# A change to a kernel

A Trainium2 kernel in Tile. Each change is traced through the code before it is run; then its result is given, and at the end why.

## The inputs

From the reference program:

~~~python
kernel_name = 'mk_macaron_d1_jaxref_r4_2dcbd9'
~~~

The reference program's inputs, by name, type and shape:

~~~text
L0_attn_x: float32 [8, 512, 512]
L0_attn_Wq: float32 [512, 1024]
L0_attn_Wk: float32 [512, 256]
L0_attn_Wv: float32 [512, 128]
L0_attn_Wo: float32 [512, 512]
L0_attn_lq1: float32 [16, 32]
L0_attn_lq2: float32 [16, 32]
L0_attn_lk1: float32 [16, 32]
L0_attn_lk2: float32 [16, 32]
L0_attn_rms_w: float32 [32]
L0_ffn_router_w: float32 [512, 16]
L0_ffn_router_b: float32 [16]
L0_ffn_expert_w: float32 [512, 512]
L0_ffn_expert_b: float32 [512]
~~~

## The kernel

This version passes the check below. Parts that the changes do not touch are left out, as marked.

~~~python
from contextlib import ExitStack
import concourse.bass as bass
import concourse.tile as tile
from concourse import mybir
from concourse._compat import with_exitstack
from concourse.masks import make_identity
F32 = mybir.dt.float32
I32 = mybir.dt.int32
AF = mybir.ActivationFunctionType
ALU = mybir.AluOpType
AX = mybir.AxisListType
PSUM = bass.MemoryType.PSUM
P = 128
B, S, E = 8, 512, 512
NT = B * S // P
TPB = S // P
EC = E // P
H, KVH, D = 16, 4, 32
R = H // KVH
NEXP = 16
TOPK = B * S // NEXP
LAM_INIT = 0.8 - 0.6 * 1.0
LN_EPS = 1e-5
RMS_EPS = 1e-8
BIG = 1e30
C_COSQ, C_SINQ, C_COSK, C_SINK = 0, S, 2 * S, 3 * S
C_SWAP = 4 * S
C_BLK = C_SWAP + P
C_LOW = C_BLK + P
C_SEG = C_LOW + P
C_ALL = C_SEG + B
@with_exitstack
def macaron_kernel(
    ctx: ExitStack,
    tc: tile.TileContext,
    x: bass.AP,
    wq: bass.AP,
    wk: bass.AP,
    wv: bass.AP,
    wo: bass.AP,
    lq1: bass.AP,
    lq2: bass.AP,
    lk1: bass.AP,
    lk2: bass.AP,
    rms_w: bass.AP,
    router_w: bass.AP,
    router_b: bass.AP,
    expert_w: bass.AP,
    expert_b: bass.AP,
    consts: bass.AP,
    out: bass.AP,
):
    nc = tc.nc
    xt = x.rearrange("b (i p) e -> b p i e", p=P)
    outt = out.rearrange("b (i p) e -> b p i e", p=P)
    keep = ctx.enter_context(tc.tile_pool(name="keep", bufs=1))
# ... lines 57 to 105 stand in the diff
    neglam = keep.tile([P, H], F32, name="neglam")
    with tc.tile_pool(name="prep", bufs=1) as prep:
        sums = []
        for n, (a, c) in enumerate(((lq1, lk1), (lq2, lk2))):
            ta = prep.tile([P, H, D], F32, name=f"lqt{n}", tag=f"lqt{n}")
            tb = prep.tile([P, H, D], F32, name=f"lkt{n}", tag=f"lkt{n}")
            nc.gpsimd.dma_start(ta, a.partition_broadcast(P))
            nc.gpsimd.dma_start(tb, c.partition_broadcast(P))
            nc.vector.tensor_mul(ta, ta, tb)
            s = prep.tile([P, H], F32, name=f"lsum{n}", tag=f"lsum{n}")
            nc.vector.tensor_reduce(s, ta, AX.X, ALU.add)
            nc.scalar.activation(s, s, AF.Exp)
            sums.append(s)
# ... lines 119 to 125 stand in the diff
            st = pool.tile([P, 6], F32, name=f"st_{tag}_{i}", tag="st")
            nc.vector.bn_stats(st, x_sb[b][:, i, :])
            nc.vector.bn_aggr(mv[:, i, :], st)
        rstd = pool.tile([P, TPB], F32, name=f"rstd_{tag}", tag="rstd")
        nc.scalar.activation(rstd, mv[:, :, 1], AF.Sqrt, bias=ln_eps)
        nc.vector.reciprocal(rstd, rstd)
        return mv, rstd
    def ffn(f: int, last: bool):
        with tc.tile_pool(name=f"ffn_y{f}", bufs=1) as yp, tc.tile_pool(
            name=f"ffn_w{f}", bufs=2
# ... lines 136 to 141 stand in the diff
                mv, rstd = layernorm_stats(wp, b, f"f{f}_{b}")
                for i in range(TPB):
                    n = b * TPB + i
                    xn = wp.tile([P, E], F32, name=f"xn{f}_{n}", tag="xn")
                    nc.vector.tensor_scalar(
                        xn, x_sb[b][:, i, :], mv[:, i, 0:1], rstd[:, i : i + 1],
                        ALU.subtract, ALU.mult,
                    )
                    tp = pt.tile([P, EC, P], F32, name=f"tp{f}_{n}", tag="tp")
                    for c in range(EC):
                        nc.tensor.transpose(tp[:, c, :], xn[:, c * P : (c + 1) * P], ident)
                    xnT = wp.tile([P, EC, P], F32, name=f"xnT{f}_{n}", tag="xnT")
                    nc.scalar.copy(xnT, tp)
                    yps = py.tile([P, E], F32, name=f"yps{f}_{n}", tag="yps")
                    for c in range(EC):
                        nc.tensor.matmul(
                            lg[:, n, :], xnT[:, c, :], rw_sb[:, c, :],
                            start=(c == 0), stop=(c == EC - 1),
                        )
                    for c in range(EC):
                        nc.tensor.matmul(
                            yps, xnT[:, c, :], we_sb[:, c, :],
                            start=(c == 0), stop=(c == EC - 1),
                        )
                    nc.vector.tensor_add(y_sb[b][:, i, :], yps, eb_sb)
            l_sb = yp.tile([P, NT, NEXP], F32, name=f"l{f}", tag="l")
            nc.vector.tensor_tensor(
                l_sb, lg, rb_sb.unsqueeze(1).to_broadcast([P, NT, NEXP]), ALU.add
            )
            mx = yp.tile([P, NT], F32, name=f"mx{f}", tag="mx")
            nc.vector.tensor_reduce(mx, l_sb, AX.X, ALU.max)
            nc.vector.tensor_tensor(
                l_sb, l_sb, mx.unsqueeze(2).to_broadcast([P, NT, NEXP]), ALU.subtract
            )
            nc.scalar.activation(l_sb, l_sb, AF.Exp)
            sm = yp.tile([P, NT], F32, name=f"sm{f}", tag="sm")
            nc.vector.tensor_reduce(sm, l_sb, AX.X, ALU.add)
            nc.vector.reciprocal(sm, sm)
            pr = yp.tile([P, TPB, B, NEXP], F32, name=f"pr{f}", tag="pr")
            nc.vector.tensor_tensor(
                pr.rearrange("p i b n -> p b i n"),
                l_sb.rearrange("p (b i) n -> p b i n", i=TPB),
                sm.rearrange("p (b i) -> p b i", i=TPB).unsqueeze(3).to_broadcast(
                    [P, B, TPB, NEXP]
                ),
                ALU.mult,
            )
            tp = pt.tile([P, TPB, P], F32, name=f"tps{f}", tag="tp")
            for i in range(TPB):
                nc.tensor.transpose(
                    tp[:, i, :], pr[:, i].rearrange("p b n -> p (b n)"), ident
                )
            st = yp.tile([P, S], F32, name=f"sT{f}", tag="sT")
            nc.vector.tensor_copy(st, tp.rearrange("p i t -> p (i t)"))
            thr = yp.tile([P, 1], I32, name=f"thr{f}", tag="thr")
            nc.vector.memset(thr, 0)
            gt = yp.tile([P, S], F32, name=f"gt{f}", tag="gt")
            for bit in range(29, -1, -1):
                cand = wp.tile([P, 1], I32, name=f"cand{f}_{bit}", tag="cand")
                nc.vector.tensor_scalar(cand, thr, 1 << bit, None, ALU.bitwise_or)
                cnt = wp.tile([P, 1], F32, name=f"cnt{f}_{bit}", tag="cnt")
                nc.vector.tensor_scalar(
                    gt, st, cand.bitcast(F32), None, ALU.is_ge, ALU.add, accum_out=cnt
                )
                tot = p1.tile([P, 1], F32, name=f"tot{f}_{bit}", tag="tot")
                nc.tensor.matmul(tot, blk, cnt, start=True, stop=True)
                ge = wp.tile([P, 1], I32, name=f"ge{f}_{bit}", tag="ge")
                nc.vector.tensor_scalar(ge, tot, TOPK - 0.5, None, ALU.is_ge)
                nc.vector.scalar_tensor_tensor(
                    thr, ge, bit, thr, ALU.logical_shift_left, ALU.bitwise_or
                )
            tf = thr.bitcast(F32)
            cg = yp.tile([P, 1], F32, name=f"cg{f}", tag="cg")
            ce = yp.tile([P, 1], F32, name=f"ce{f}", tag="ce")
            eq = yp.tile([P, S], F32, name=f"eq{f}", tag="eq")
            nc.vector.tensor_scalar(gt, st, tf, None, ALU.is_gt, ALU.add, accum_out=cg)
            nc.vector.tensor_scalar(eq, st, tf, None, ALU.is_equal, ALU.add, accum_out=ce)
            tot = p1.tile([P, 1], F32, name=f"tote{f}", tag="tot")
            nc.tensor.matmul(tot, blk, cg, start=True, stop=False)
            nc.tensor.matmul(tot, low, ce, start=False, stop=True)
            need = yp.tile([P, 1], F32, name=f"need{f}", tag="need")
            nc.vector.tensor_scalar(need, tot, -1.0, float(TOPK), ALU.mult, ALU.add)
            rank = yp.tile([P, S], F32, name=f"rank{f}", tag="rank")
            nc.vector.tensor_tensor_scan(rank, eq, eq, 0.0, ALU.add, ALU.max)
            nc.vector.scalar_tensor_tensor(eq, rank, need, eq, ALU.is_le, ALU.mult)
            nc.vector.tensor_add(gt, gt, eq)
            nc.vector.tensor_mul(gt, gt, st)
            cps = p1.tile([P, TPB, B], F32, name=f"cps{f}", tag="tot")
            for i in range(TPB):
                nc.tensor.matmul(
                    cps[:, i, :], gt[:, i * P : (i + 1) * P], seg, start=True, stop=True
                )
            wt = yp.tile([P, TPB, B], F32, name=f"wt{f}", tag="wt")
            nc.vector.tensor_scalar(wt, cps, 0.5, None, ALU.mult)
            for b in range(B):
                for i in range(TPB):
                    nc.vector.scalar_tensor_tensor(
                        x_sb[b][:, i, :], y_sb[b][:, i, :], wt[:, i, b : b + 1],
                        x_sb[b][:, i, :], ALU.mult, ALU.add,
                    )
                if last:
# ... lines 243 to 453 stand in the diff
_OUT = ((B, S, E), "float32")
def _constants():
    import numpy as np
    c = np.zeros((P, C_ALL), np.float32)
    p = np.arange(P)
    theta = (1.0 / np.float32(10000.0) ** (np.arange(0, 2 * D, 2, dtype=np.float32) / np.float32(2 * D))).astype(np.float32)
    ang = np.arange(S, dtype=np.float32)[None, :] * theta[(p % (2 * D)) // 2][:, None]
    cos, sin = np.cos(ang), np.sin(ang)
    sin = np.where(p % 2 == 0, -1.0, 1.0)[:, None].astype(np.float32) * sin
    neg = np.float32(-1.0 / np.sqrt(D))
    c[:, C_COSQ : C_COSQ + S], c[:, C_SINQ : C_SINQ + S] = neg * cos, neg * sin
    c[:, C_COSK : C_COSK + S], c[:, C_SINK : C_SINK + S] = cos, sin
    c[p, C_SWAP + (p ^ 1)] = 1.0
    same = p[:, None] % NEXP == p[None, :] % NEXP
    c[:, C_BLK : C_BLK + P] = same
    c[:, C_LOW : C_LOW + P] = same & (p[:, None] // NEXP < p[None, :] // NEXP)
    c[p, C_SEG + p // NEXP] = 1.0
    return c
def kernel(**inputs):
    import numpy as np
    import concourse.bacc as bacc
    from concourse.bass_utils import run_bass_kernel_spmd
    a = {n: np.asarray(v) for n, v in inputs.items()}
    wq = a["L0_attn_Wq"].reshape(E, 2, 2, R, 2 * D).transpose(0, 1, 3, 2, 4).reshape(E, 2 * H * D)
    wo = a["L0_attn_Wo"].reshape(KVH, R, D, E).transpose(1, 0, 2, 3).reshape(E, E)
    arrays = {
        "x": a["L0_attn_x"],
        "wq": wq,
        "wk": a["L0_attn_Wk"],
        "wv": a["L0_attn_Wv"],
        "wo": wo,
        "lq1": a["L0_attn_lq1"],
        "lq2": a["L0_attn_lq2"],
        "lk1": a["L0_attn_lk1"],
        "lk2": a["L0_attn_lk2"],
        "rms_w": a["L0_attn_rms_w"],
        "router_w": a["L0_ffn_router_w"],
        "router_b": a["L0_ffn_router_b"],
        "expert_w": a["L0_ffn_expert_w"],
        "expert_b": a["L0_ffn_expert_b"],
        "consts": _constants(),
    }
    arrays = {f"in_{n}_dram": np.ascontiguousarray(v) for n, v in arrays.items()}
    nc = bacc.Bacc("TRN2", target_bir_lowering=False, num_devices=1)
    args = [
        nc.dram_tensor(n, v.shape, mybir.dt.from_np(v.dtype), kind="ExternalInput").ap()
        for n, v in arrays.items()
    ]
    args.append(
# ... lines 503 to 508 left out
~~~

## The check

Each version is built for the chip and then run in the instruction-level simulator with its race detector on. The run must end, and the outputs must be finite and agree with the reference within bounds. A version can fail by a data race, a semaphore race, a deadlock, NaN or inf, wrong values, a read of memory that it has not written, or a refusal by the build. The simulator fills memory that was never written with NaN and refuses most reads of bytes that still belong to an earlier tile. Tile gives a tile its slot at its first write; tiles of one tag take their slots in the order in which the code first writes them, while other ready work may be reordered; a deadlock over slots is found when the kernel is built.

## Change 1, to the kernel above

~~~diff
--- before.py
+++ after.py
@@ -57,49 +57,46 @@
     x_sb = [keep.tile([P, TPB, E], F32, name=f"x{b}", tag=f"x{b}") for b in range(B)]
     for b in range(B):
         (nc.sync if b % 2 == 0 else nc.scalar).dma_start(x_sb[b], xt[b])
-    we_sb = keep.tile([P, EC, E], F32, name="we_sb")
     rw_sb = keep.tile([P, EC, NEXP], F32, name="rw_sb")
-    eb_sb = keep.tile([P, E], F32, name="eb_sb")
     rb_sb = keep.tile([P, NEXP], F32, name="rb_sb")
     nc.gpsimd.dma_start(rw_sb, router_w.rearrange("(c p) n -> p c n", p=P))
-    nc.gpsimd.dma_start(we_sb, expert_w.rearrange("(c p) n -> p c n", p=P))
-    nc.gpsimd.dma_start(eb_sb, expert_b.partition_broadcast(P))
     nc.gpsimd.dma_start(rb_sb, router_b.partition_broadcast(P))
-    cst = keep.tile([P, C_ALL], F32, name="cst")
-    nc.gpsimd.dma_start(cst, consts)
-    cosq, sinq = cst[:, C_COSQ : C_COSQ + S], cst[:, C_SINQ : C_SINQ + S]
-    cosk, sink = cst[:, C_COSK : C_COSK + S], cst[:, C_SINK : C_SINK + S]
-    swap = cst[:, C_SWAP : C_SWAP + P]
-    blk = cst[:, C_BLK : C_BLK + P]
-    low = cst[:, C_LOW : C_LOW + P]
-    seg = cst[:, C_SEG : C_SEG + B]
+    cst = keep.tile([P, C_BLK - C_COSK], F32, name="cst")
+    nc.gpsimd.dma_start(cst, consts[:, C_COSK:C_BLK])
+    cosk, sink = cst[:, :S], cst[:, S : 2 * S]
+    swap = cst[:, C_SWAP - C_COSK : C_SWAP - C_COSK + P]
     ident = keep.tile([P, P], F32, name="ident")
     make_identity(nc, ident)
     mpos = keep.tile([P, S], F32, name="mpos")
-    mneg = keep.tile([P, S], F32, name="mneg")
-    for m, fill in ((mpos, BIG), (mneg, -BIG)):
-        nc.gpsimd.memset(m, 0.0)
+    nc.gpsimd.memset(mpos, 0.0)
+    nc.gpsimd.affine_select(
+        out=mpos, in_=mpos, compare_op=ALU.is_ge, fill=BIG, base=S - P, pattern=[[-1, S]],
+        channel_multiplier=1,
+    )
+    hsum = keep.tile([P, 4], F32, name="hsum")
+    nc.gpsimd.memset(hsum, 1.0 / D)
+    for base, mult in ((0, 1), (D - 1, -1)):
         nc.gpsimd.affine_select(
-            out=m,
-            in_=m,
-            compare_op=ALU.is_ge,
-            fill=fill,
-            base=S - P,
-            pattern=[[-1, S]],
-            channel_multiplier=1,
+            out=hsum, in_=hsum, compare_op=ALU.is_ge, fill=0.0, base=base,
+            pattern=[[-D * mult, 4]], channel_multiplier=mult,
         )
+    mhalf = keep.tile([P, 2 * H], F32, name="mhalf")
+    nc.gpsimd.memset(mhalf, -0.5)
     ln_eps = keep.tile([P, 1], F32, name="ln_eps")
     nc.gpsimd.memset(ln_eps, LN_EPS)
-    rms_eps = keep.tile([P, 1], F32, name="rms_eps")
-    nc.gpsimd.memset(rms_eps, RMS_EPS)
     wq_sb = keep.tile([P, EC, 2 * H * D], F32, name="wq_sb")
     wk_sb = keep.tile([P, EC, 2 * KVH * D], F32, name="wk_sb")
     wv_sb = keep.tile([P, EC, KVH * D], F32, name="wv_sb")
-    wo_sb = keep.tile([P, R, E], F32, name="wo_sb")
+    wo_sb = keep.tile([P, 2, 2, E], F32, name="wo_sb")
     nc.gpsimd.dma_start(wk_sb, wk.rearrange("(c p) n -> p c n", p=P))
     nc.gpsimd.dma_start(wv_sb, wv.rearrange("(c p) n -> p c n", p=P))
     nc.gpsimd.dma_start(wq_sb, wq.rearrange("(c p) n -> p c n", p=P))
-    nc.gpsimd.dma_start(wo_sb, wo.rearrange("(r p) n -> p r n", p=P))
+    wo_v = wo.rearrange("(rh rl gp par d) n -> par rh d gp rl n", rh=2, rl=2, gp=2, par=2)
+    for par in range(2):
+        for rh in range(2):
+            p0 = (2 * par + rh) * D
+            for gp in range(2):
+                nc.sync.dma_start(wo_sb[p0 : p0 + D, gp], wo_v[par, rh, :, gp])
     rms_sb = keep.tile([P, 1], F32, name="rms_sb")
     for g in range(KVH):
         nc.gpsimd.dma_start(rms_sb[g * D : (g + 1) * D, :], rms_w.rearrange("(d o) -> d o", o=1))
@@ -119,7 +116,8 @@
         nc.vector.tensor_sub(neglam, sums[1], sums[0])
         nc.vector.tensor_scalar_add(neglam, neglam, -LAM_INIT)
         nc.vector.tensor_scalar(rms_sb, rms_sb, 1.0 - LAM_INIT, None, ALU.mult)
-        nc.vector.tensor_scalar(wo_sb, wo_sb, rms_sb, None, ALU.mult)
+        wo_f = wo_sb.rearrange("p a b n -> p (a b n)")
+        nc.vector.tensor_scalar(wo_f, wo_f, rms_sb, None, ALU.mult)
     def layernorm_stats(pool, b, tag):
         mv = pool.tile([P, TPB, 2], F32, name=f"mv_{tag}", tag="mv")
         for i in range(TPB):
@@ -136,6 +134,14 @@
         ) as wp, tc.tile_pool(name=f"ffn_t{f}", bufs=2, space=PSUM) as pt, tc.tile_pool(
             name=f"ffn_p{f}", bufs=3, space=PSUM
         ) as py, tc.tile_pool(name=f"ffn_1{f}", bufs=1, space=PSUM) as p1:
+            we_sb = yp.tile([P, EC, E], F32, name=f"we{f}", tag="we")
+            eb_sb = yp.tile([P, E], F32, name=f"eb{f}", tag="eb")
+            nc.sync.dma_start(we_sb, expert_w.rearrange("(c p) n -> p c n", p=P))
+            nc.sync.dma_start(eb_sb, expert_b.partition_broadcast(P))
+            sel = yp.tile([P, C_ALL - C_BLK], F32, name=f"sel{f}", tag="sel")
+            nc.sync.dma_start(sel, consts[:, C_BLK:])
+            blk, low = sel[:, :P], sel[:, P : 2 * P]
+            seg = sel[:, C_SEG - C_BLK : C_SEG - C_BLK + B]
             y_sb = [yp.tile([P, TPB, E], F32, name=f"y{f}_{b}", tag=f"y{b}") for b in range(B)]
             lg = p1.tile([P, NT, NEXP], F32, name=f"lg{f}", tag="lg")
             for b in range(B):
@@ -243,211 +249,456 @@
                     (nc.sync if b % 2 == 0 else nc.scalar).dma_start(outt[b], x_sb[b])
     def attention():
         with tc.tile_pool(name="at", bufs=2) as ap, tc.tile_pool(
-            name="at_sc", bufs=2, space=PSUM
-        ) as psc, tc.tile_pool(name="at_t", bufs=3, space=PSUM) as pt, tc.tile_pool(
-            name="at_av", bufs=1, space=PSUM
-        ) as pav:
-            def bank(name):
-                return pt.tile([P, 4, P], F32, name=name, tag="t")
-            def load_tokens(b):
-                mv, rstd = layernorm_stats(ap, b, f"a{b}")
-                hT = ap.tile([P, EC, S], F32, name=f"hT{b}", tag="hT", bufs=1)
+            name="at_sc", bufs=1, space=PSUM
+        ) as psc, tc.tile_pool(name="at_t", bufs=1, space=PSUM) as pt, tc.tile_pool(
+            name="at_m", bufs=2, space=PSUM
+        ) as pm, tc.manual_schedule():
+            QSCALE = -1.0 / float(D) ** 0.5
+            def misc(name):
+                return pm.tile([P, S], F32, name=name, tag="m")
+            def norm_chain(b, st):
+                st["mv"] = ap.tile([P, TPB, 2], F32, name=f"mv{b}", tag="mv")
+                rstd = ap.tile([P, TPB], F32, name=f"rstd{b}", tag="rstd")
+                nmr = ap.tile([P, TPB], F32, name=f"nmr{b}", tag="nmr")
+                st["hT"] = ap.tile([P, EC, S], F32, name=f"hT{b}", tag="hT", bufs=1)
+                mv = st["mv"]
+                def stats(i):
+                    s6 = ap.tile([P, 6], F32, name=f"s6_{b}_{i}", tag="s6")
+                    nc.vector.bn_stats(s6, x_sb[b][:, i, :])
+                    nc.vector.bn_aggr(mv[:, i, :], s6)
+                def scale():
+                    nc.gpsimd.tensor_scalar(rstd, mv[:, :, 1], LN_EPS, None, ALU.add)
+                    nc.gpsimd.tensor_tensor(rstd, rstd, mhalf[:, :TPB], ALU.pow)
+                    nc.gpsimd.tensor_tensor(nmr, mv[:, :, 0], rstd, ALU.mult)
+                    nc.gpsimd.tensor_scalar(nmr, nmr, -1.0, None, ALU.mult)
+                hs = {}
+                def apply(i):
+                    hs[i] = ap.tile([P, E], F32, name=f"h{b}_{i}", tag="h", bufs=1)
+                    nc.gpsimd.tensor_scalar(
+                        hs[i], x_sb[b][:, i, :], rstd[:, i : i + 1], nmr[:, i : i + 1],
+                        ALU.mult, ALU.add,
+                    )
+                ps = {}
+                def turn_pe(i):
+                    ps[i] = misc(f"htp{b}_{i}")
+                    for c in range(EC):
+                        nc.tensor.transpose(
+                            ps[i][:, c * P : (c + 1) * P], hs[i][:, c * P : (c + 1) * P], ident
+                        )
+                def turn_act(i):
+                    nc.scalar.copy(
+                        st["hT"][:, :, i * P : (i + 1) * P],
+                        ps[i].rearrange("p (c t) -> p c t", c=EC),
+                    )
                 for i in range(TPB):
-                    h = ap.tile([P, E], F32, name=f"h{b}_{i}", tag="h")
-                    nc.vector.tensor_scalar(
-                        h, x_sb[b][:, i, :], mv[:, i, 0:1], rstd[:, i : i + 1],
-                        ALU.subtract, ALU.mult,
-                    )
-                    tp = bank(f"htp{b}_{i}")
-                    for c in range(EC):
-                        nc.tensor.transpose(tp[:, c, :], h[:, c * P : (c + 1) * P], ident)
-                    nc.scalar.copy(hT[:, :, i * P : (i + 1) * P], tp)
-                vps = bank(f"vps{b}")
+                    yield dict(DVE=lambda i=i: stats(i), cost=0.8)
+                yield dict(POOL=lambda: (scale(), apply(0)), cost=1.0)
                 for i in range(TPB):
+                    yield dict(
+                        PE=lambda i=i: turn_pe(i), ACT=lambda i=i: turn_act(i),
+                        POOL=(lambda i=i: apply(i + 1)) if i + 1 < TPB else None, cost=1.0,
+                    )
+            def value_chain(b, st):
+                v = ap.tile([P, TPB, KVH * D], F32, name=f"v{b}", tag="v")
+                st["v"] = v
+                ps = {}
+                def pe(h):
+                    ps[h] = misc(f"vps{b}_{h}")
+                    for ii in range(2):
+                        i = 2 * h + ii
+                        for c in range(EC):
+                            nc.tensor.matmul(
+                                ps[h][:, ii * P : (ii + 1) * P],
+                                st["hT"][:, c, i * P : (i + 1) * P], wv_sb[:, c, :],
+                                start=(c == 0), stop=(c == EC - 1),
+                            )
+                def act(h):
+                    nc.scalar.copy(
+                        v[:, 2 * h : 2 * h + 2, :].rearrange("p i d -> p (i d)"),
+                        ps[h][:, : 2 * P],
+                    )
+                for h in range(2):
+                    yield dict(PE=lambda h=h: pe(h), ACT=lambda h=h: act(h), cost=2.0)
+            def rope_chain(b, gp, n, st):
+                name = f"r{b}_{gp}_{n}"
+                c0 = gp * P if n == 0 else (gp * R + n - 1) * P
+                w = wk_sb if n == 0 else wq_sb
+                t = {}
+                def a_pe():
+                    t["ps"] = misc(f"{name}_ps")
                     for c in range(EC):
                         nc.tensor.matmul(
-                            vps[:, i, :], hT[:, c, i * P : (i + 1) * P], wv_sb[:, c, :],
+                            t["ps"], w[:, c, c0 : c0 + P], st["hT"][:, c, :],
                             start=(c == 0), stop=(c == EC - 1),
                         )
-                v = ap.tile([P, TPB, KVH * D], F32, name=f"v{b}", tag="v")
-                nc.scalar.copy(v, vps)
-                return hT, v
-            def rope(hT, w, cos, sin, name, tag, bufs):
-                ps = bank(f"{name}_ps").rearrange("p a t -> p (a t)")
-                for c in range(EC):
-                    nc.tensor.matmul(
-                        ps, w[:, c, :], hT[:, c, :], start=(c == 0), stop=(c == EC - 1)
-                    )
-                raw = ap.tile([P, S], F32, name=f"{name}_raw", tag="raw")
-                nc.scalar.copy(raw, ps)
-                sw = bank(f"{name}_sw").rearrange("p a t -> p (a t)")
-                nc.tensor.matmul(sw, swap, raw, start=True, stop=True)
-                o = ap.tile([P, S], F32, name=name, tag=tag, bufs=bufs)
-                nc.vector.tensor_mul(o, sw, sin)
-                nc.gpsimd.tensor_mul(raw, raw, cos)
-                nc.vector.tensor_add(o, o, raw)
-                return o
-            def project(b, gp, hT):
-                k = rope(hT, wk_sb[:, :, gp * P : (gp + 1) * P], cosk, sink, f"k{b}_{gp}", "k", 3)
-                q = []
-                for r in range(R):
-                    n = gp * R + r
-                    q.append(
-                        rope(hT, wq_sb[:, :, n * P : (n + 1) * P], cosq, sinq,
-                             f"q{b}_{gp}_{r}", "q", 9)
-                    )
-                return k, q
+                def a_act():
+                    t["raw"] = ap.tile([P, S], F32, name=f"{name}_raw", tag="raw")
+                    nc.scalar.activation(
+                        t["raw"], t["ps"], AF.Copy, scale=1.0 if n == 0 else QSCALE
+                    )
+                def b_pe():
+                    t["sw"] = misc(f"{name}_sw")
+                    nc.tensor.matmul(t["sw"], swap, t["raw"], start=True, stop=True)
+                def b_pool():
+                    t["rc"] = ap.tile([P, S], F32, name=f"{name}_rc", tag="rc")
+                    nc.gpsimd.tensor_mul(t["rc"], t["raw"], cosk)
+                def b_dve():
+                    o = ap.tile([P, S], F32, name=name, tag=f"kq{n}")
+                    st["kq"][gp][n] = o
+                    nc.vector.tensor_mul(o, t["sw"], sink)
+                def c_dve():
+                    o = st["kq"][gp][n]
+                    nc.vector.tensor_add(o, o, t["rc"])
+                yield dict(PE=a_pe, ACT=a_act, cost=3.5)
+                yield dict(PE=b_pe, POOL=b_pool, DVE=b_dve, cost=1.2)
+                yield dict(DVE=c_dve, cost=0.6)
+            def finish_chain(b, i, st):
+                name = f"f{b}_{i}"
+                aT = st["aT"][:, i]
+                t = {}
+                def a_pool():
+                    t["sq"] = ap.tile([P, 4, P], F32, name=f"{name}_sq", tag="sq", bufs=1)
+                    nc.gpsimd.tensor_mul(t["sq"], aT, aT)
+                    t["u"] = ap.tile([P, H], F32, name=f"{name}_u", tag="u")
+                    z2 = st["z2"][:, i * H : (i + 1) * H]
+                    nc.gpsimd.tensor_tensor(t["u"], z2, z2, ALU.mult)
+                def b_pe():
+                    t["ss"] = misc(f"{name}_ss")
+                    for c in range(4):
+                        nc.tensor.matmul(
+                            t["ss"][:, c * 4 : (c + 1) * 4], t["sq"][:, c, :], hsum,
+                            start=True, stop=True,
+                        )
+                def b_dve():
+                    nc.vector.scalar_tensor_tensor(
+                        t["u"], t["u"], RMS_EPS, t["ss"][:, :H], ALU.mult, ALU.add
+                    )
+                def b_pool():
+                    nc.gpsimd.tensor_tensor(t["u"], t["u"], mhalf[:, :H], ALU.pow)
+                    t["ux"] = ap.tile([P, 4, P], F32, name=f"{name}_ux", tag="sq", bufs=1)
+                    nc.gpsimd.tensor_copy(
+                        t["ux"].rearrange("p c (h d) -> p (c h) d", d=D),
+                        t["u"].unsqueeze(2).to_broadcast([P, H, D]),
+                    )
+                def c_pe():
+                    t["f"] = misc(f"{name}_f")
+                    for c in range(4):
+                        nc.tensor.transpose(
+                            t["f"][:, c * P : (c + 1) * P],
+                            t["ux"][:, c, :], ident,
+                        )
+                def c_dve():
+                    t["an"] = ap.tile([P, 4, P], F32, name=f"{name}_an", tag="sq", bufs=1)
+                    nc.vector.tensor_tensor(
+                        t["an"], aT, t["f"].rearrange("p (c q) -> p c q", c=4), ALU.mult
+                    )
+                def d_pe():
+                    t["o"] = misc(f"{name}_o")
+                    for c in range(4):
+                        nc.tensor.matmul(
+                            t["o"], t["an"][:, c, :], wo_sb[:, c // 2, c % 2, :],
+                            start=(c == 0), stop=(c == 3),
+                        )
+                def d_dve():
+                    nc.vector.tensor_add(x_sb[b][:, i, :], x_sb[b][:, i, :], t["o"])
+                yield dict(POOL=a_pool, cost=0.5)
+                yield dict(PE=b_pe, DVE=b_dve, POOL=b_pool, cost=1.0)
+                yield dict(PE=c_pe, DVE=c_dve, cost=1.0)
+                yield dict(PE=d_pe, DVE=d_dve, cost=3.5)
             def scores(u):
-                b, gp, i, par, r, k, q = (u[x] for x in ("b", "gp", "i", "par", "r", "k", "q"))
-                name = f"{b}_{gp}_{i}_{par}_{r}"
-                n = (i + 1) * P
-                sc = psc.tile([P, 2, S], F32, name=f"sc{name}", tag="sc")
-                e = ap.tile([P, 2, S], F32, name=f"e{name}", tag="e", bufs=3)
-                nb = ap.tile([P, 2], F32, name=f"nb{name}", tag="nb", bufs=4)
-                z = ap.tile([P, 2], F32, name=f"z{name}", tag="z", bufs=4)
-                for a in range(2):
-                    d0 = (2 * par + a) * D
-                    nc.tensor.matmul(
-                        sc[:, a, :n], q[r][d0 : d0 + D, i * P : (i + 1) * P],
-                        k[d0 : d0 + D, :n], start=True, stop=True,
-                    )
-                for a in range(2):
-                    nc.vector.tensor_tensor_reduce(
-                        out=e[:, a, :n], in0=sc[:, a, :n], in1=mpos[:, S - n :],
-                        scale=1.0, scalar=3e38, op0=ALU.add, op1=ALU.min,
-                        accum_out=nb[:, a : a + 1],
-                    )
-                    nc.scalar.activation(
-                        e[:, a, :n], e[:, a, :n], AF.Exp, bias=nb[:, a : a + 1], scale=-1.0,
-                        accum_out=z[:, a : a + 1],
-                    )
-                u.update(name=name, n=n, e=e, z=z)
+                i, n, nr, r0 = u["i"], u["n"], u["nr"], u["r0"]
+                kq = u["st"]["kq"][u["gp"]]
+                u["sc"] = [
+                    psc.tile([P, S], F32, name=f"sc{u['id']}_{j}", tag=f"sc{j}")
+                    for j in range(4)
+                ]
+                for r in range(nr):
+                    for j in range(4):
+                        nc.tensor.matmul(
+                            u["sc"][j][:, r * n : (r + 1) * n],
+                            kq[1 + r0 + r][j * D : (j + 1) * D, i * P : (i + 1) * P],
+                            kq[0][j * D : (j + 1) * D, :n], start=True, stop=True,
+                        )
+            def energies(u, js):
+                n, nr = u["n"], u["nr"]
+                if js[0] == 0:
+                    u["e"] = ap.tile([P, 4, S], F32, name=f"e{u['id']}", tag="e")
+                    u["nb"] = ap.tile([P, 4 * R], F32, name=f"nb{u['id']}", tag="nb")
+                    u["z"] = ap.tile([P, 4 * R], F32, name=f"z{u['id']}", tag="z")
+                for j in js:
+                    for r in range(nr):
+                        c = j * nr + r
+                        nc.vector.tensor_tensor_reduce(
+                            out=u["e"][:, j, r * n : (r + 1) * n],
+                            in0=u["sc"][j][:, r * n : (r + 1) * n], in1=mpos[:, S - n :],
+                            scale=1.0, scalar=3e38, op0=ALU.add, op1=ALU.min,
+                            accum_out=u["nb"][:, c : c + 1],
+                        )
+            def exps(u):
+                n, nr = u["n"], u["nr"]
+                for j in range(4):
+                    for r in range(nr):
+                        c = j * nr + r
+                        e = u["e"][:, j, r * n : (r + 1) * n]
+                        nc.scalar.activation(
+                            e, e, AF.Exp, bias=u["nb"][:, c : c + 1], scale=-1.0,
+                            accum_out=u["z"][:, c : c + 1],
+                        )
+            def factors(u):
+                nr = u["nr"]
+                u["rz"] = ap.tile([P, 4 * R], F32, name=f"rz{u['id']}", tag="rz")
+                nc.vector.reciprocal(u["rz"][:, : 4 * nr], u["z"][:, : 4 * nr])
+                u["nrz"] = ap.tile([P, 2, R], F32, name=f"nrz{u['id']}", tag="nrz")
+                rz0 = u["rz"][:, : 4 * nr].rearrange("p (q a r) -> p q a r", q=2, a=2)[:, :, 0, :]
+                nc.vector.tensor_scalar(u["nrz"][:, :, :nr], rz0, -1.0, None, ALU.mult)
+            def weigh(u):
+                n, nr, r0, gp = u["n"], u["nr"], u["r0"], u["gp"]
+                zl = ap.tile([P, 2, R], F32, name=f"zl{u['id']}", tag="zl")
+                z0 = u["z"][:, : 4 * nr].rearrange("p (q a r) -> p q a r", q=2, a=2)[:, :, 0, :]
+                nl = neglam.rearrange("p (g q r) -> p g q r", g=2, q=2)[:, gp, :, r0 : r0 + nr]
+                nc.gpsimd.tensor_tensor(zl[:, :, :nr], z0, nl, ALU.mult)
+                for par in range(2):
+                    j = 2 * par + 1
+                    for r in range(nr):
+                        c = j * nr + r
+                        e = u["e"][:, j, r * n : (r + 1) * n]
+                        nc.gpsimd.tensor_scalar(
+                            e, e, u["rz"][:, c : c + 1], zl[:, par, r : r + 1], ALU.mult, ALU.mult
+                        )
+                    ed = u["e"][:, j, : nr * n].rearrange("p (r n) -> p r n", r=nr)[:, :, n - P :]
+                    nc.gpsimd.affine_select(
+                        out=ed, in_=ed, compare_op=ALU.is_ge, fill=-BIG, base=0,
+                        pattern=[[0, nr], [-1, P]], channel_multiplier=1,
+                    )
             def difference(u):
-                name, n, e, z = (u[x] for x in ("name", "n", "e", "z"))
-                g = 2 * u["gp"] + u["par"]
-                h = g * R + u["r"]
-                rz = ap.tile([P, 2], F32, name=f"rz{name}", tag="rz", bufs=4)
-                nc.vector.reciprocal(rz, z)
-                cf = ap.tile([P, 1], F32, name=f"cf{name}", tag="cf", bufs=4)
-                nc.vector.scalar_tensor_tensor(
-                    cf, z[:, 0:1], neglam[:, h : h + 1], rz[:, 1:2], ALU.mult, ALU.mult
+                n, nr = u["n"], u["nr"]
+                u["t"] = ap.tile([P, 2, S], F32, name=f"t{u['id']}", tag="t")
+                u["nm"] = ap.tile([P, 2, R], F32, name=f"nm{u['id']}", tag="nm")
+                for par in range(2):
+                    for r in range(nr):
+                        s = slice(r * n, (r + 1) * n)
+                        nc.vector.tensor_tensor_reduce(
+                            out=u["t"][:, par, s], in0=u["e"][:, 2 * par, s],
+                            in1=u["e"][:, 2 * par + 1, s],
+                            scale=u["nrz"][:, par, r : r + 1], scalar=3e38,
+                            op0=ALU.add, op1=ALU.min, accum_out=u["nm"][:, par, r : r + 1],
+                        )
+            def exps2(u):
+                n, nr, gp, i = u["n"], u["nr"], u["gp"], u["i"]
+                z2 = u["st"]["z2"]
+                for par in range(2):
+                    for r in range(nr):
+                        rr = u["r0"] + r
+                        col = i * H + (gp * 2 + rr % 2) * 4 + par * 2 + rr // 2
+                        t = u["t"][:, par, r * n : (r + 1) * n]
+                        nc.scalar.activation(
+                            t, t, AF.Exp, bias=u["nm"][:, par, r : r + 1], scale=-1.0,
+                            accum_out=z2[:, col : col + 1],
+                        )
+            def turn_pe(u):
+                n, nr, i = u["n"], u["nr"], u["i"]
+                if u["r0"] == 0:
+                    u["grp"]["eT"] = ap.tile(
+                        [P, 2, i + 1, R, P], F32, name=f"eT{u['id']}", tag=f"eT{i % 2}", bufs=1
+                    )
+                u["tp"] = [
+                    pt.tile([P, S], F32, name=f"tp{u['id']}_{par}", tag=f"tp{par}")
+                    for par in range(2)
+                ]
+                for par in range(2):
+                    for c in range(i + 1):
+                        for r in range(nr):
+                            o = (c * nr + r) * P
+                            nc.tensor.transpose(
+                                u["tp"][par][:, o : o + P],
+                                u["t"][:, par, r * n + c * P : r * n + (c + 1) * P], ident,
+                            )
+            def turn_copy(u, par):
+                nr, r0, i = u["nr"], u["r0"], u["i"]
+                o = u["grp"]["eT"][:, par, :, r0 : r0 + nr, :]
+                s = u["tp"][par][:, : (i + 1) * nr * P].rearrange(
+                    "p (c r t) -> p c r t", c=i + 1, r=nr
                 )
-                t = ap.tile([P, S], F32, name=f"t{name}", tag="t", bufs=3)
-                nc.vector.scalar_tensor_tensor(
-                    t[:, :n], e[:, 1, :n], cf, e[:, 0, :n], ALU.mult, ALU.add
+                if par == 0:
+                    nc.vector.tensor_copy(o, s)
+                else:
+                    nc.scalar.copy(o, s)
+            def values_pe(u):
+                i, gp = u["i"], u["gp"]
+                eT, v = u["grp"]["eT"], u["st"]["v"]
+                av = misc(f"av{u['id']}")
+                u["av"] = av
+                for c in range(i + 1):
+                    for par in range(2):
+                        g = 2 * gp + par
+                        for rh in range(2):
+                            p0 = (2 * par + rh) * D
+                            nc.tensor.matmul(
+                                av[p0 : p0 + D, : 2 * P], v[:, c, g * D : (g + 1) * D],
+                                eT[:, par, c, 2 * rh : 2 * rh + 2, :].rearrange(
+                                    "p r t -> p (r t)"
+                                ),
+                                start=(c == 0), stop=(c == i), tile_position=(0, p0),
+                            )
+            def values_out(u):
+                gp, i = u["gp"], u["i"]
+                nc.vector.tensor_copy(
+                    u["st"]["aT"][:, i, 2 * gp : 2 * gp + 2, :].rearrange("p r t -> p (r t)"),
+                    u["av"][:, : 2 * P],
                 )
-                m = ap.tile([P, 1], F32, name=f"m{name}", tag="m", bufs=4)
-                nc.vector.tensor_tensor_reduce(
-                    out=t[:, :n], in0=t[:, :n], in1=mneg[:, S - n :], scale=1.0, scalar=-3e38,
-                    op0=ALU.add, op1=ALU.max, accum_out=m,
-                )
-                nm = ap.tile([P, 1], F32, name=f"nm{name}", tag="nm", bufs=4)
-                nc.vector.scalar_tensor_tensor(nm, m, -1.0, rz[:, 0:1], ALU.mult, ALU.mult)
-                col = u["i"] * H + u["r"] * KVH + g
-                nc.scalar.activation(
-                    t[:, :n], t[:, :n], AF.Exp, bias=nm, scale=rz[:, 0:1],
-                    accum_out=u["z2"][:, col : col + 1],
-                )
-                u.update(e2=t)
-            def turn(u):
-                name, i, r, e2 = (u[x] for x in ("name", "i", "r", "e2"))
-                g = 2 * u["gp"] + u["par"]
-                tp = bank(f"tp{name}")
-                for c in range(i + 1):
-                    nc.tensor.transpose(tp[:, c, :], e2[:, c * P : (c + 1) * P], ident)
-                if r == 0:
-                    eT = ap.tile([P, TPB, R, P], F32, name=f"eT{name}", tag="eT")
-                    u["group"]["eT"] = eT
-                eT = u["group"]["eT"]
-                nc.scalar.copy(eT[:, : i + 1, r, :], tp[:, : i + 1, :])
-                if r < R - 1:
-                    return
-                pair = u["pair"]
-                if u["par"] == 0:
-                    pair["av"] = pav.tile([P, S], F32, name=f"av{name}", tag="av")
-                av = pair["av"]
-                for c in range(i + 1):
-                    nc.tensor.matmul(
-                        av[g * D : (g + 1) * D, :], u["v"][:, c, g * D : (g + 1) * D],
-                        eT[:, c].rearrange("p r t -> p (r t)"),
-                        start=(c == 0), stop=(c == i),
-                    )
-                if u["par"] == 1:
-                    p0 = 2 * u["gp"] * D
-                    nc.vector.tensor_copy(
-                        u["aT"][p0 : p0 + 2 * D, i, :], av[p0 : p0 + 2 * D, :]
-                    )
-            def finish(b, aT, z2):
-                a_sb = aT.rearrange("p i (h d) -> p i h d", d=D)
-                ss = ap.tile([P, TPB * H], F32, name=f"ss{b}", tag="ss", bufs=1)
-                for i in range(TPB):
-                    tp = bank(f"atp{b}_{i}")
-                    for r in range(R):
-                        nc.tensor.transpose(tp[:, r, :], aT[:, i, r * P : (r + 1) * P], ident)
-                    nc.scalar.copy(a_sb[:, i].rearrange("p h d -> p (h d)"),
-                                   tp.rearrange("p r t -> p (r t)"))
-                    sq = ap.tile([P, H, D], F32, name=f"sq{b}_{i}", tag="h")
-                    nc.gpsimd.tensor_mul(sq, a_sb[:, i], a_sb[:, i])
-                    nc.vector.tensor_reduce(ss[:, i * H : (i + 1) * H], sq, AX.X, ALU.add)
-                rz2 = ap.tile([P, TPB * H], F32, name=f"rz2_{b}", tag="rz2", bufs=1)
-                nc.vector.reciprocal(rz2, z2)
-                nc.vector.tensor_mul(ss, ss, rz2)
-                nc.vector.tensor_mul(ss, ss, rz2)
-                nc.scalar.activation(ss, ss, AF.Sqrt, bias=rms_eps, scale=1.0 / D)
-                nc.vector.reciprocal(ss, ss)
-                nc.vector.tensor_mul(ss, ss, rz2)
-                for i in range(TPB):
-                    nc.vector.tensor_tensor(
-                        a_sb[:, i], a_sb[:, i],
-                        ss[:, i * H : (i + 1) * H].unsqueeze(2).to_broadcast([P, H, D]),
-                        ALU.mult,
-                    )
-                    af = a_sb[:, i].rearrange("p h d -> p (h d)")
-                    tp = bank(f"otp{b}_{i}")
-                    for r in range(R):
-                        nc.tensor.transpose(tp[:, r, :], af[:, r * P : (r + 1) * P], ident)
-                    anT = ap.tile([P, R, P], F32, name=f"anT{b}_{i}", tag="raw")
-                    nc.scalar.copy(anT, tp)
-                    ops = bank(f"ops{b}_{i}").rearrange("p a t -> p (a t)")
-                    for r in range(R):
-                        nc.tensor.matmul(
-                            ops, anT[:, r, :], wo_sb[:, r, :], start=(r == 0), stop=(r == R - 1)
-                        )
-                    nc.vector.tensor_add(x_sb[b][:, i, :], x_sb[b][:, i, :], ops)
-            late, later = [], []
-            def step(u):
+            def run(item, skip=()):
+                for eng in ("PE", "ACT", "DVE", "POOL"):
+                    if eng not in skip and item.get(eng):
+                        item[eng]()
+            def new_batch(b):
+                return dict(kq=[{}, {}])
+            sts = {0: new_batch(0)}
+            for ch in (norm_chain(0, sts[0]), value_chain(0, sts[0]),
+                       *(rope_chain(0, 0, n, sts[0]) for n in range(R + 1))):
+                for it in ch:
+                    run(it)
+            blocks = []
+            phases = []
+            for b in range(B):
+                for gp in range(2):
+                    first = len(blocks)
+                    for i in range(TPB):
+                        nr = (4, 2, 1, 1)[i]
+                        grp = {}
+                        for r0 in range(0, R, nr):
+                            blocks.append(dict(
+                                id=f"{b}_{gp}_{i}_{r0}", b=b, gp=gp, i=i, n=(i + 1) * P, nr=nr,
+                                r0=r0, grp=grp, last=(r0 + nr == R), phase=2 * b + gp,
+                                k=len(blocks),
+                            ))
+                    phases.append((first, len(blocks)))
+            done = {}
+            def chains(ph):
+                b, gp = divmod(ph, 2)
+                if gp == 0:
+                    for n in range(R + 1):
+                        yield None, rope_chain(b, 1, n, sts[b])
+                        if b > 0 and n in (1, 3):
+                            yield (b - 1, 1, 2 + n // 2), finish_chain(b - 1, 2 + n // 2, sts[b - 1])
+                else:
+                    if b + 1 < B:
+                        sts[b + 1] = new_batch(b + 1)
+                        yield None, norm_chain(b + 1, sts[b + 1])
+                    yield (b, 1, 0), finish_chain(b, 0, sts[b])
+                    if b + 1 < B:
+                        yield "wait", value_chain(b + 1, sts[b + 1])
+                        for n in range(R + 1):
+                            yield None, rope_chain(b + 1, 0, n, sts[b + 1])
+                            if n == 1:
+                                yield (b, 1, 1), finish_chain(b, 1, sts[b])
+                    else:
+                        yield (b, 1, 1), finish_chain(b, 1, sts[b])
+            class Side:
+                def __init__(self, ph):
+                    self.todo = [(need, list(ch)) for need, ch in chains(ph)]
+                    self.total = sum(it["cost"] for _, ch in self.todo for it in ch)
+                    self.spent = 0.0
+                    self.turn = 0
+                def next(self, not_from=None):
+                    ok, norms = [], False
+                    for need, ch in self.todo:
+                        if need == "wait" and ok:
+                            break
+                        if need is None or need == "wait" or need in done:
+                            if need in done:
+                                if norms:
+                                    continue
+                                norms = True
+                            ok.append(ch)
+                        if len(ok) == 2 or need == "wait":
+                            break
+                    if not ok:
+                        return None
+                    self.turn += 1
+                    ch = ok[self.turn % len(ok)]
+                    if ch is not_from:
+                        return None
+                    it = ch.pop(0)
+                    self.todo = [x for x in self.todo if x[1]]
+                    self.spent += it["cost"]
+                    return it, ch
+            def take(side, until, most=99):
+                items, ch = [], None
+                while side.todo and len(items) < most and side.spent < until * side.total - 1e-6:
+                    got = side.next(ch if most < 99 else None)
+                    if got is None:
+                        break
+                    it, ch = got
+                    items.append(it)
+                return items
+            K = len(blocks)
+            side = None
+            for k in range(K + 4):
+                u = blocks[k] if k < K else None
+                get = lambda d: blocks[k - d] if 0 <= k - d < K else None
+                u1, u2, u3 = get(1), get(2), get(3)
+                if u is not None and (k == 0 or blocks[k - 1]["phase"] != u["phase"]):
+                    if u["gp"] == 0:
+                        st = sts[u["b"]]
+                        st["aT"] = ap.tile([P, TPB, 4, P], F32, name=f"aT{u['b']}", tag="aT",
+                                           bufs=1)
+                        st["z2"] = ap.tile([P, TPB * H], F32, name=f"z2_{u['b']}", tag="z2")
+                    side = Side(u["phase"])
+                    lo, hi = phases[u["phase"]]
+                    tot = sum(blocks[m]["nr"] * blocks[m]["n"] + 400 * blocks[m]["nr"]
+                              for m in range(lo, hi - 1))
+                    acc = 0.0
                 if u is not None:
+                    u["st"] = sts[u["b"]]
+                if k == 0:
                     scores(u)
-                if later:
-                    turn(later.pop(0))
-                if late:
-                    w = late.pop(0)
-                    difference(w)
-                    later.append(w)
                 if u is not None:
-                    late.append(u)
-            hT, v = load_tokens(0)
-            first = project(0, 0, hT)
-            for b in range(B):
-                aT = ap.tile([P, TPB, S], F32, name=f"aT{b}", tag="aT", bufs=1)
-                z2 = ap.tile([P, TPB * H], F32, name=f"z2_{b}", tag="z2")
-                for gp in range(2):
-                    if gp == 1:
-                        first = project(b, 1, hT)
-                    k, q = first
-                    for i in range(TPB):
-                        pair = {}
-                        for par in range(2):
-                            group = {}
-                            for r in range(R):
-                                step(dict(b=b, gp=gp, i=i, par=par, r=r, k=k, q=q, v=v, aT=aT,
-                                          z2=z2, pair=pair, group=group))
-                step(None)
-                step(None)
-                if b + 1 < B:
-                    hT, v = load_tokens(b + 1)
-                    first = project(b + 1, 0, hT)
-                finish(b, aT, z2)
+                    w = u["nr"] * u["n"] + 400 * u["nr"]
+                    half, full = (acc + w / 2) / tot, (acc + w) / tot
+                    acc += w
+                else:
+                    half = full = 2.0
+                if u3 is not None and u3["last"]:
+                    values_pe(u3)
+                change = k + 1 < K and blocks[k + 1]["phase"] != u["phase"]
+                f1 = [] if change else take(side, half, 1 if u3 is not None and u3["last"] else 2)
+                for it in f1:
+                    if it.get("PE"):
+                        it["PE"]()
+                if u2 is not None:
+                    exps2(u2)
+                if u is not None:
+                    energies(u, (0, 1))
+                if u1 is not None:
+                    factors(u1)
+                    weigh(u1)
+                if u is not None:
+                    energies(u, (2, 3))
+                if u2 is not None:
+                    turn_pe(u2)
+                if k + 1 < K:
+                    blocks[k + 1]["st"] = sts[blocks[k + 1]["b"]]
+                    if change:
+                        for it in take(side, 2.0):
+                            run(it)
+                    scores(blocks[k + 1])
+                if u is not None:
+                    exps(u)
+                if u3 is not None and u3["last"]:
+                    values_out(u3)
+                    done[(u3["b"], u3["gp"], u3["i"])] = k
+                if u2 is not None:
+                    turn_copy(u2, 0)
+                    turn_copy(u2, 1)
+                for it in f1:
+                    run(it, skip=("PE",))
+                for it in take(side, full):
+                    run(it)
+                if u1 is not None:
+                    difference(u1)
+            for i in (2, 3):
+                for it in finish_chain(B - 1, i, sts[B - 1]):
+                    run(it)
     ffn(0, False)
     attention()
     ffn(1, True)
~~~

### Trace

1. Hunks in order.
- Hunk 1: `we_sb`, `eb_sb`, `mneg`, `rms_eps` leave `keep`; `cst` shrinks to 1152 columns; `hsum` [P,4] and `mhalf` [P,32] are new; `wo_sb` becomes [P,2,2,E], loaded by 8 DMAs.
- Hunk 2: `wo_sb` is scaled through the flat view `wo_f`.
- Hunk 3: `we_sb`, `eb_sb`, `sel` (`blk`, `low`, `seg`) are loaded per `ffn` in `yp`.
- Hunk 4: `attention` is rewritten under `tc.manual_schedule()`. PSUM tags are `sc0..3`, `tp0..1`, `m` (2 slots). SBUF tags `aT`, `sq`, `h`, `hT`, `eT0/1` have `bufs=1`. `finish_chain` items are interleaved with score blocks.

2. Constants. `C_SWAP - C_COSK` = 1024, so `swap` is columns 1024..1151 of 1152. `sel` has 264 columns and `seg` is 256..263. The `wo_sb` DMAs cover p0 = 0, 32, 64, 96 for both `gp`, so `wo_f` reads written bytes only.

3. PSUM banks: 4 + 2 + 2 = 8 of 8. `scores` sends row tile j to its own tile `sc{j}`. `values_pe` opens four groups in one bank at p0 = 0, 32, 64, 96. The Trainium skill, "PSUM — Partial Sum Buffer", states that groups in different quadrants of a bank are independent, which covers these four `start` flags.

4. SBUF during attention, bytes per partition, small tiles padded to 32.
- `keep`: 65536 + 256 + 64 + 4608 + 512 + 2048 + 32 + 128 + 32 + 16384 + 4096 + 2048 + 8192 + 32 + 64 = 104032.
- Large `at` tags: hT 8192, h 2048, v 4096, raw 4096, rc 4096, kq 20480, sq 2048, e 16384, t 8192, eT0 12288, eT1 16384, aT 8192 = 106496.
- Small `at` tags: mv, rstd, nmr, s6 256; u 128; nb, z, rz 384; nrz, zl, nm 192; z2 512 = 1472.
- Total 212000. The Trainium skill, "SBUF — State Buffer", gives about 208 KiB usable, about 212,800 bytes. It fits by about 800 bytes.

5. Operands. GpSimd touches SBUF tiles only (among them `rstd`, `hs`, `raw`, `aT`, `u`, `e`). Each DVE instruction has at most one PSUM tensor input (among them `sw`, `ss`, `f`, `o`, `sc`). On `ALU.pow` on GpSimd, and on an AP as `scale` of `tensor_tensor_reduce`, the Trainium skill does not say; both stay open.

6. Who holds `aT`? It is one slot: `tag="aT", bufs=1`, created at the first block of each `gp == 0` phase. The writer is `values_out` on DVE. The readers are `a_pool` and `c_dve` of `finish_chain`. `chains` places `finish_chain(b - 1, 2)` and `finish_chain(b - 1, 3)` inside phase (b, gp 0). Do both finish reading aT0 before aT1 is first written?

7. A phase has 1 + 2 + 4 + 4 = 11 blocks, so phase (1,0) starts at k = 22. Block 22 has `last` true (nr = 4), becomes `u3` at k = 25, and `values_out` first writes aT1 there. `done[(0,1,2)]` is set at k = 20 and `done[(0,1,3)]` at k = 24.

8. Side work of that phase. The list is R0, R1, F2, R2, R3, F3, R4. Rope items cost 3.5, 1.2, 0.6 and finish items 0.5, 1, 1, 3.5, so the total is 38.5. `tot` = 2112 + 2·1312 + 4·784 + 3·912 = 10608.
- k=22, limits 3.83 / 7.67: R1a, R0a, R1b; spent 8.2.
- k=23, limits 10.05 / 12.43: R0b, R1c, then R0c, R2a; spent 14.1.
- k=24, limits 14.81 / 17.19: F2a, then R2b, F2b, R2c; spent 17.4.
- k=25, limits 18.61 / 20.03: `values_pe` writes `av` of block 22; `f1` = F2c (PE part only); `values_out` writes aT1; only then `run(it, skip=("PE",))` emits F2's `c_dve`; then R3a; spent 21.9.
- k=26, limits 21.46 / 22.88: F2d; spent 25.4.
- k=27: `u3` is block 24 (i = 1, r0 = 2, last), so `values_pe` writes a second `av`. No item of F3 has been emitted.

9. The cycle in code order. At k = 25 the DVE copy into aT1 needs the single slot, which is freed only after every reader of aT0. F2's `c_dve`, `nc.vector.tensor_tensor(t["an"], aT, ...)`, reads aT0 and is written after that copy on the same engine, as is F3's. If `manual_schedule` keeps code order, the copy waits on instructions behind it. How `manual_schedule` orders work is not printed, so the reordered case is tested next.

10. The cycle with reordering allowed. `values_out` of block 22 stalls, and its `av` keeps one `m` slot. F2's `f`, R3's `ps` and F2's `o` pass through the other slot. At k = 27 the second `av` takes that slot, and its only reader also writes aT1. F3's `ss` and `f` are `misc` tiles written later in code, and tiles of one tag are first written in code order. So `ss` needs an `m` slot, both slots wait on aT1, aT1 waits on F3's `c_dve`, and `c_dve` needs `f`, which follows `ss`. The cycle closes under either ordering, and for every b from 1 to 7.

11. Other single-slot tags.
- `sq`: sq, ux and an are each written after the previous tile's last reader (`b_pe`, `c_pe`), and the `norms` flag admits one finish chain at a time.
- `h`: `apply(i + 1)` follows `turn_pe(i)`.
- `m` on a phase change: `u3` is i = 3, r0 = 0, not last, so no `av` is live while the side list drains.
- `kq{n}`: two slots; the older tile's last `scores` is emitted before the next phase's side work begins.
None of these adds a cycle.

12. Reads of written bytes. `rz`, `z`, `nb` are read in `[: 4 * nr]`, which c = j·nr + r fills. `z2` columns `(gp*2 + rr%2)*4 + par*2 + rr//2` cover 0..15 per i. The `av` columns `: 2 * P` are written on all four quadrants before the copy. The masked entries set to `-BIG` give a large positive `t` after the negative scale, and exp of its negation is 0, so the values stay finite.

13. Weighing. The `aT` slot cycle of steps 9 and 10 is certain on every schedule and is found when the kernel is built, before any value is computed. Only a refusal while tracing could come earlier: GpSimd `pow`, the AP `scale`, or the space margin of about 800 bytes. Those are possible but unsupported by the printed lines. The forecast is a deadlock over the single `aT` slot at the start of batch 1.

Verdict before the run: it deadlocks (chance of passing: 4 in 100).

### Result

The version deadlocked.

~~~text
DeadlockException: Deadlock detected!
Tile aT1_3029 (needed by I-3388, InstTensorCopy from kernel.py::545) is waiting for a slot of tag 'aT' of pool 'at' (bufs=1); all of that tag's slots are held by aT0_1416.
Tile r1_1_3_ps_3393 (needed by I-3394, InstMatmult from kernel.py::330) is waiting for a slot of tag 'm' of pool 'at_m' (bufs=2); all of that tag's slots are held by av1_0_0_0_3328, f0_2_f_3333.
If the tiles on a line above must be live at the same time, raise bufs= for their tag or give some of them another tag.
  line 756, in kernel: with tile.TileContext(nc) as tc:
~~~

## Trying a fix

Steps 9 and 10 found this: `aT1_3029` waits on `aT0_1416`, and `r1_1_3_ps_3393` on `av1_0_0_0_3328` and `f0_2_f_3333`. A repair must free each row block of `aT` separately, since a second full slot adds 8192 bytes against the about 800 left in step 4.

~~~diff
--- before.py
+++ after.py
@@ -355,5 +355,5 @@
             def finish_chain(b, i, st):
                 name = f"f{b}_{i}"
-                aT = st["aT"][:, i]
+                aT = st["aT"][i]
                 t = {}
                 def a_pool():
@@ -544,5 +544,5 @@
                 gp, i = u["gp"], u["i"]
                 nc.vector.tensor_copy(
-                    u["st"]["aT"][:, i, 2 * gp : 2 * gp + 2, :].rearrange("p r t -> p (r t)"),
+                    u["st"]["aT"][i][:, 2 * gp : 2 * gp + 2, :].rearrange("p r t -> p (r t)"),
                     u["av"][:, : 2 * P],
                 )
@@ -641,6 +641,8 @@
                     if u["gp"] == 0:
                         st = sts[u["b"]]
-                        st["aT"] = ap.tile([P, TPB, 4, P], F32, name=f"aT{u['b']}", tag="aT",
-                                           bufs=1)
+                        st["aT"] = [
+                            ap.tile([P, 4, P], F32, name=f"aT{u['b']}_{i}", tag=f"aT{i}", bufs=1)
+                            for i in range(TPB)
+                        ]
                         st["z2"] = ap.tile([P, TPB * H], F32, name=f"z2_{u['b']}", tag="z2")
                     side = Side(u["phase"])
~~~

Batch 1 writes its blocks 0 and 1 at k = 25 and 27, after their old readers drained at k = 21. Block 2 is written at k = 31, after F2 ends at k = 26; block 3 at k = 35, after F3 drained at k = 32. Four tiles of 2048 bytes keep the total at 212000. A hidden numerical or race fault remains possible, but the recounted slots and layouts favour a pass. Chance of passing: 86 in 100.

The patched version passed the check.

The pass confirms that the four row tiles remove the cycle; the version was not run on a chip. The patch cures the fault for the check, adds no order and keeps the delayed finish chains and the 8192 bytes. "Steps 9 and 10 found this" is too wide: the `m` holders fit step 9's code order, while step 10 lets `f0_2_f` pass on. "Must free each row block" is too strict: emitting the old `aT` readers before `values_out` would be another place to mend.

Two of the block numbers in the try are late. The side limit reaches the full total at the last block but one of a phase, so the readers of row blocks 0 and 1 are all emitted by k = 20, not at k = 21. Continuing the count of step 8 puts F3's `c_dve` and its last item at k = 30, not 32. Both come before the writes they have to precede, so the argument for the patch stands.

## Why change 1 failed

The message shows `aT1` waiting for the one slot that `aT0` holds. A tile's release depends on all its accessors, so `aT0` keeps the slot until its last reader. `f0_2_f` still holds its slot, and its only reader is F2's `c_dve`, written behind the waiting copy. The copy was therefore not overtaken: under `tc.manual_schedule()` the build kept VectorE's work in code order here. The original kernel had one `aT` slot too, but wrote `finish(b, aT, z2)` in full before the next batch's first write.

On a chip. The build stops while the instructions are being ordered, so no program exists and nothing reaches a chip.

The trace in hindsight. The forecast of a deadlock was right. Steps 7 to 9 decided it and hold: the hand run of k = 25 puts the copy before the reader in `c_dve`.

Step 9 rested on the unprinted behaviour of `manual_schedule`. The message shows a cycle in code order, with one `m` slot held by F2's `f`, so the reordered case of step 10 was not what the build reached. The patched version keeps GpSimd `pow`, the AP `scale` and the 212000-byte total of step 4. The build and the simulator accept the two operand forms and the allocation, which settles nothing about the chip.

To carry over. When a change delays one batch's epilogue into the next batch's loop, take each tag the epilogue reads and run the emission order by hand, looking for the write that needs a slot still held. No reader that the slot waits for may itself wait for that write, whether through an engine's kept code order or through another tile or slot. Writing every old reader before that write, where no slot that those readers need is held by a tile that waits for that write, is the plain way to ensure it.
